# A change to a kernel

A Trainium2 kernel in raw Bass. Each change is traced through the code before it is run; then its result is given, and at the end why.

## The inputs

From the reference program:

~~~python
kernel_name = 'mk_decoder_postln_d1_seqx_r8_6ca796'
~~~

The reference program's inputs, by name, type and shape:

~~~text
x: float32 [32, 128, 128]
ctx_1024: float32 [32, 128, 128]
mask_BxS2_bf0: bool [32, 128]
L0_attn_wq: float32 [128, 128]
L0_attn_wk: float32 [128, 128]
L0_attn_wv: float32 [128, 128]
L0_attn_wo: float32 [128, 128]
L0_xattn_Wq: float32 [128, 128]
L0_xattn_bq: float32 [128]
L0_xattn_Wk: float32 [128, 128]
L0_xattn_bk: float32 [128]
L0_xattn_Wv: float32 [128, 128]
L0_xattn_bv: float32 [128]
L0_ffn_Wr: float32 [8, 128]
L0_ffn_br: float32 [8]
L0_ffn_W1: float32 [8, 512, 128]
L0_ffn_b1: float32 [8, 512]
L0_ffn_W2: float32 [8, 128, 512]
L0_ffn_b2: float32 [8, 128]
L0_ffn_gamma: float32 [128]
L0_ffn_beta: float32 [128]
~~~

## The kernel

This version passes the check below. Parts that the changes do not touch are left out, as marked.

~~~python
from contextlib import ExitStack
import concourse.bass as bass
from concourse import mybir
def decoder_layer(nc, x, ctx_1024, mask, wq, wk, wv, wo, Wq, bq, Wk, bk, Wv, bv,
                  Wr, br, W1, b1, W2, b2, gamma, beta, out):
    F32, BF16, F16 = mybir.dt.float32, mybir.dt.bfloat16, mybir.dt.float16
    U8, U32, I32 = mybir.dt.uint8, mybir.dt.uint32, mybir.dt.int32
    ALU, ACT, AX = mybir.AluOpType, mybir.ActivationFunctionType, mybir.AxisListType
    B, P, D = x.shape
    H, HD = 16, D // 16
    E, F = W1.shape[0], W1.shape[1]
    FC = F // P
    TB = 4
    T = B // TB
    NT = TB * P
    HS = 64
    HR = P // HS
    HG = H // HR
    X_SCALE = 8.0
    HP = 11
# ... lines 21 to 36 stand in the diff
        def sb(name, shape, dt=F32):
            return ctx.enter_context(nc.sbuf_tensor(name, shape, dt))
# ... lines 39 to 43 left out
        def after(eng, s, n):
            eng.wait_ge(s, n + CREDIT)
        def after_dma(eng, s, n):
            eng.wait_ge(s, 16 * (n + CREDIT))
        class Chain:
# ... lines 49 to 53 left out
            def settle(self):
                self.eng.wait_ge(self.s, self.n + self.turn)
# ... lines 56 to 74 left out
        W2_hi = sb("W2_hi", [P, E * FC, D], F16)
        W2_lo = sb("W2_lo", [P, E * FC, D], F16)
# ... lines 77 to 89 left out
        sel = sb("sel", [P, E, P], BF16)
# ... lines 91 to 99 left out
        PS = ctx.enter_context(nc.psum_tensor("PS", [P, 8, 512], F32))
# ... lines 101 to 118 left out
        consts = ctx.enter_context(nc.semaphore("consts"))
        route_consts = ctx.enter_context(nc.semaphore("route_consts"))
# ... lines 121 to 236 left out
        proj_psum = sem("proj_psum")
        qkv_copied = sem("qkv_copied")
# ... lines 239 to 272 left out
        run_first = sb("run_first", [P, 2, E])
# ... lines 274 to 279 left out
        identh = sb("identh", [P, P], F16)
        unit_no = sb("unit_no", [P, NUS[0]])
        units = sb("units", [P, E])
        ends = sb("ends", [P, E])
        past = sb("past", [P, NUS[0], E])
        owner = sb("owner", [P, NUS[0]])
        first_unit = sb("first_unit", [P, NUS[0]])
# ... lines 287 to 314 stand in the diff
        rstd3 = sb("rstd3", [P, 2, TB])
        bn4 = sb("bn4", [P, 2, TB, 6])
# ... lines 317 to 320 left out
        shift3 = sb("shift3", [P, 2, TB])
        shift4 = sb("shift4", [P, 2, TB])
        xT_bias_set = ctx.enter_context(nc.semaphore("xT_bias_set"))
        rows_preset = ctx.enter_context(nc.semaphore("rows_preset"))
        padded = ctx.enter_context(nc.semaphore("padded"))
# ... lines 326 to 341 left out
        count_psum = ctx.enter_context(nc.semaphore("count_psum"))
        count_read = ctx.enter_context(nc.semaphore("count_read"))
        tab_ready = ctx.enter_context(nc.semaphore("tab_ready"))
        unit_in = [ctx.enter_context(nc.semaphore(f"unit_in{n}")) for n in range(XD)]
        ids_ready = ctx.enter_context(nc.semaphore("ids_ready"))
        t_psum = ctx.enter_context(nc.semaphore("t_psum"))
        xuT_ready = ctx.enter_context(nc.semaphore("xuT_ready"))
        h_psum = ctx.enter_context(nc.semaphore("h_psum"))
        h_hi_ready = ctx.enter_context(nc.semaphore("h_hi_ready"))
        h_lo_ready = ctx.enter_context(nc.semaphore("h_lo_ready"))
# ... lines 352 to 358 stand in the diff
        n3_ready = ctx.enter_context(nc.semaphore("n3_ready"))
        shift4_ready = ctx.enter_context(nc.semaphore("shift4_ready"))
        ve3_ready = ctx.enter_context(nc.semaphore("ve3_ready"))
        rstd3_ready = ctx.enter_context(nc.semaphore("rstd3_ready"))
# ... lines 363 to 369 stand in the diff
            return bass.ds(TB * t + i, 1)
        def tile(t):
            return bass.ds(TB * t, TB)
# ... lines 373 to 375 left out
        def turns(eng, lag, body, chain=None, steps=0):
            for u in range(lag):
                body(u, u % 2, lambda l, u=u: 0 <= u - l < T)
            with eng.Fori(0, (T - lag) // 2) as pair:
                if chain:
                    first = chain.n
# ... lines 382 to 391 left out
        def slots(j, side, first, end, by=1):
# ... lines 393 to 416 left out
        def diagonal(b):
            return v_frame[:, b].rearrange("p a (n c) -> p a n c", n=8)[:, :, :, 0:HD + 1]
# ... lines 419 to 425 stand in the diff
            return 0 if t < GROUPS[0][1] else 1
        def unit_group(j):
            return 0 if j < NUS[0] else 1
        def need(eng, s, n):
            if n > 0:
                eng.wait_ge(s, n)
        block = ctx.enter_context(nc.Block())
        def bcast_dma(eng, dst, src, s):
            eng.dma_start(dst, src.rearrange("(a n) -> a n", a=1).broadcast_to((P, src.shape[0]))).then_inc(s, 16)
        @block.sync
        def _(sp):
            for s in counters:
                sp.sem_inc(s, 16 * CREDIT if s in (shuffled, y_in, ctx_in) else CREDIT)
            for n, w in enumerate((wq, wk, wv, wo)):
                sp.dma_start(w_raw[:, n, :], w).then_inc(w_in, 16)
            sp.dma_start(mask8[:], mask).then_inc(w_in, 16)
            sp.dma_start(X[:, 0:TB, :], x[0:TB].rearrange("b s d -> s b d")).then_inc(x0_in, 16)
            sp.dma_start(W1_raw[:], W1.rearrange("e (c p) d -> p (e c) d", p=P)).then_inc(w1_in, 16)
            sp.dma_start(b1_rows[:], b1.rearrange("e (c p) -> (e c) p", p=P)).then_inc(w1_in, 16)
            sp.dma_start(Wr_raw[:], Wr).then_inc(w1_in, 16)
            sp.dma_start(br_col[:], br.rearrange("(e a) -> e a", a=1)).then_inc(w1_in, 16)
            sp.dma_start(W2_raw[:], W2.rearrange("e d f -> d e f")).then_inc(ffn_in, 16)
            for n in range(3):
                sp.dma_start(b2_rep[n * E:(n + 1) * E, :], b2).then_inc(ffn_in, 16)
            sp.dma_start(X[:, TB:B, :], x[TB:B].rearrange("b s d -> s b d")).then_inc(x_in, 16)
            for n, w in enumerate((Wq, Wk, Wv)):
                sp.dma_start(W_raw[:, n, :], w).then_inc(xw_in, 16)
# ... lines 453 to 470 left out
            with sp.Fori(0, T) as t:
                after(sp, cT_psum, t)
                sp.dma_start(cs[:], ctx_1024[tile(t)].rearrange("b s d -> s b d")).then_inc(ctx_in, 16)
            def load_unit(j):
                if j >= XD:
# ... lines 476 to 494 stand in the diff
            for j in range(NUS[0]):
                load_unit(j)
            for t in range(T - 2, T):
                posted_by(sp, t)
# ... lines 499 to 523 stand in the diff
            ch(pool.memset(ident[:], 0.0))
            ch(pool.memset(ident16[:], 0.0))
            ch(pool.memset(sel[:], 1.0))
# ... lines 527 to 529 left out
            for m in (ident, ident16):
                pool.affine_select(out=m[:], in_=m[:], compare_op=ALU.not_equal, fill=1.0, base=0,
                                   pattern=[[-1, P]], channel_multiplier=1).then_inc(consts, 1)
# ... lines 533 to 544 left out
            pool.tensor_tensor(sel[:], bc(diag_sum[:], P), sel[:], ALU.mult).then_inc(consts, 1)
# ... lines 546 to 550 left out
            ch(pool.memset(b2_rows[:], 0.0))
            for g in range(2):
                ch(pool.iota(run_first[:, g, :], pattern=[[CAP[g] // P, E]], base=BASE[g] // P, channel_multiplier=0,
                             allow_small_or_imprecise_dtypes=True))
# ... lines 555 to 561 stand in the diff
            pool.affine_select(out=identh[:], in_=identh[:], compare_op=ALU.not_equal, fill=1.0, base=0,
# ... lines 563 to 569 stand in the diff
                after(pool, x1_ready, u + 1)
# ... lines 571 to 587 left out
            def a_turn(u, parity, there):
                first = isinstance(u, int) and u == 0
                for j in range(TB):
# ... lines 591 to 609 left out
                    if first and j == 2:
                        pool.wait_ge(x_ms, 2)
                        pool.tensor_tensor(rms1[:, TB:B], ssq1[:, TB:B], half[:, TB:B], ALU.pow).then_inc(x_rms, 1)
# ... lines 613 to 623 left out
            def number_rows(t):
# ... lines 625 to 628 left out
                ch(pool.iota(staged[:, t % 2, :, :, D].bitcast(I32), pattern=[[P, TB], [B * P, 2]], base=NT * t,
                             channel_multiplier=1))
                ch.settle()
                pool.wait_ge(spot_ready, t + 1)
                if t == 0:
                    pool.wait_ge(padded, 16 * PADS)
            def post_rows(t, i, a):
                pool.indirect_dma_start(xs[:], bass.IndirectOffsetOnAxis(ap=spot_u[:, t % 2, a, i:i + 1], axis=0),
                                        staged[:, t % 2, i, a, :], None).then_inc(posted[t % 2], 16)
# ... lines 638 to 672 left out
            unrolled_turns(2, b_turn)
# ... lines 674 to 681 stand in the diff
            def add_beta(t):
                pool.wait_ge(y_summed, t + 1)
                pool.tensor_tensor(X[:, TB * t:TB * t + TB, :], X[:, TB * t:TB * t + TB, :],
                                   bet[:].unsqueeze(1).broadcast_to((P, TB, D)), ALU.add).then_inc(x2_beta, 1)
            def center(t):
                invert(t, ve3, rstd3, ve3_ready, rstd3_ready)
                add_beta(t)
            def finish(t):
                invert(t, ve4, rstd4, ve4_ready, rstd4_ready)
            invert_roots(T + 1)
            number_rows(T - 2)
            for i in range(TB):
                for a in range(2):
# ... lines 695 to 709 stand in the diff
            finish(6)
            finish(7)
        @block.tensor
        def _(pe):
# ... lines 714 to 716 left out
            pe.transpose(PS[:, 1, 0:B], mask_f[:], ident[0:B, 0:B]).then_inc(first_psum, 1)
# ... lines 718 to 801 left out
            def score_experts(t):
                pe.wait_ge(xT_ready, t + 1)
                if t == 0:
                    pe.wait_ge(xT_bias_set, 1)
                    pe.wait_ge(route_consts, 6)
# ... lines 807 to 819 left out
            def count(g):
                pe.wait_ge(run_ready, GROUPS[g][1])
                pe.matmul(PS[:, 6, 0:E], ones16[:], run16[:, g, :], start=True, stop=True).then_inc(count_psum, 1)
            def b_turn(u, parity, there):
# ... lines 824 to 829 left out
                def half_scores(a, left, right, used, ready):
                    for g in range(HG // 2):
                        for r in range(HR):
                            rows = slice(HS * r, HS * r + used)
# ... lines 834 to 836 left out
                def route_step(j):
                    if not route_turn(u):
                        return
                    after(pe, qkv_copied, min(TB * u + j, B))
                    if j == 0:
                        turn_tile(u - 3)
                    elif j == 1:
                        score_experts(u - 3)
                    elif j == 3:
                        if u == GROUPS[0][1] + 3:
                            pe.wait_ge(count_read, 1)
                        rank(u - 3)
                for j in range(TB):
                    k = TB * u + j - 1
                    l, i = divmod(j - 3, TB)
# ... lines 852 to 859 left out
                    if there(-l):
# ... lines 861 to 863 left out
                        after(pe, qkv_copied, k)
                        if route_turn(u) and j == 1:
                            pe.wait_ge(xT_ready, u - 2)
                        if route_turn(u) and j == 2:
                            pe.wait_ge(lg_copied, u - 2)
                        if route_turn(u - 1) and j == 0:
                            pe.wait_ge(rank_read, u - 3)
                        pe.matmul(PS[:, 6, 0:D], x1T[:, i, :], W_T[:, 0, :], start=True, stop=True)
                        pe.matmul(PS[:, 6, D:3 * D], cT[:, i, :], W_T[:, 1:3, :].rearrange("p a d -> p (a d)"),
                                  start=True, stop=True).then_inc(proj_psum, 1)
                    if there(-((j - 7) // TB)):
# ... lines 875 to 901 left out
                    def half_shifted(a):
                        l, i = divmod(j - 5, TB)
                        if there(-l):
                            after(pe, qmT_ready, k - 3)
                            after(pe, max_done, 2 * (k - 2) + a + 1 if there(-((j - 3) // TB)) else 2 * B)
                            after(pe, p_ready, 2 * (k - 5) + a + 1)
                            half_scores(a, KT[:, i], QmT[:, i % 2], 6 * HD + 4, scoreT_psum)
                    half_shifted(0)
                    route_step(j)
                    if j == 2 and u == GROUPS[0][1] + 3:
                        count(0)
                    half_outputs(0)
                    l, i = divmod(j - 2, TB)
                    if there(-l):
# ... lines 916 to 931 left out
            after(pe, att_ready, B)
            def turn_over(j):
# ... lines 934 to 966 stand in the diff
                    turn_tile(T - 1)
                elif n == 1:
                    score_experts(T - 1)
                elif n == 2:
                    rank(T - 1)
                elif n == 3:
                    pe.wait_ge(rank_read, T)
                    count(1)
# ... lines 975 to 978 left out
            for j in range(NU):
                if j == NUS[0]:
                    pe.wait_ge(tab_ready, 2)
                owner_of[j] = pe.value_load(unit_tab[0:1, 1, j:j + 1], min_val=0, max_val=E - 1)
# ... lines 983 to 990 stand in the diff
        @block.scalar
        def _(act):
            def x_squares(first, end):
                for b in range(first, end):
# ... lines 995 to 1002 left out
            act.copy(w_intT[:, 2:4, :], wT[:, 2:4, :]).then_inc(w_intT_ready, 1)
            act.wait_ge(x_scaled, 1)
            def scale_rows(dst, src, scale):
                for i in range(TB):
                    last = act.activation(dst(i), src(i), ACT.Copy, scale=scale(i))
                return last
# ... lines 1009 to 1014 left out
            def a_turn(u, parity, there):
                for j in range(TB):
                    k = TB * u + j
                    l, i = divmod(j - 2, TB)
                    if there(-l):
                        after(act, s1_ready, k - 1)
                        after(act, av_prod, k - 3)
                        act.activation(E1[:, i % 2, :], S1d[:, i % 2, :], ACT.Exp,
                                       scale=c_qk[:, batch(u + l, i)]).then_inc(e1_ready, 1)
# ... lines 1024 to 1027 left out
                    if j == 0 and there(0):
                        after(act, xqT_psum, u + 1)
                        after(act, qkv_psum, TB * u)
                        act.copy(xqT[:].rearrange("p a d -> p (a d)"), PS[:, 0, 0:256].bitcast(BF16)).then_inc(xqT_ready, 1)
                    if j == 2 and there(2):
                        after(act, yqT_psum, u - 1)
                        after(act, wo_psum, u - 2)
                        act.copy(yqT[:].rearrange("p a d -> p (a d)"), PS[:, 3, 0:256].bitcast(BF16)).then_inc(yqT_ready, 1)
# ... lines 1036 to 1051 left out
                    if there(0):
# ... lines 1053 to 1055 left out
                        act.copy(qkv[:, j, :], PS[:, 1 + j % 2, 0:3 * D]).then_inc(qkv_ready, 1)
# ... lines 1057 to 1063 left out
                    if j == 3 and there(2):
                        scale_rows(lambda i: X[:, batch(u - 2, i), :], lambda i: z1c[:, i, :],
                                   lambda i: rstd1[:, i:i + 1]).then_inc(x1_ready, 1)
# ... lines 1067 to 1075 stand in the diff
                    if isinstance(u, int) and u == 0 and j == 2:
                        act.wait_ge(small_psum, 1)
                        act.copy(Wr_T[:], PS[:, 3, 64:64 + E])
                        act.copy(W_T[:].rearrange("p a d -> p (a d)"), PS[:, 3, D:4 * D]).then_inc(small_ready, 1)
            turns(act, 2, a_turn)
            after(act, frames_clear, 1)
            def second_norm(u):
                act.wait_ge(shift2_ready, u - 1)
                for i in range(TB):
                    last = act.activation(X[:, TB * (u - 2) + i, :], z2[:, i, :], ACT.Identity, bias=shift2[:, i:i + 1],
                                          scale=rstd2[:, i:i + 1])
                last.then_inc(x2_ready, 1)
            def turned(t):
                act.wait_ge(xT_psum, t + 1)
                need(act, lg_psum, t)
                act.activation(xT[0:D - 1, :], PS[0:D - 1, 6, :], ACT.Copy, scale=X_SCALE).then_inc(xT_ready, 1)
            def high_rows(t):
# ... lines 1093 to 1097 left out
                act.activation(staged_h[:, t % 2, :, :, 0:D - 1],
                               X[:, TB * t:TB * t + TB, 0:D - 1].unsqueeze(2).broadcast_to((P, TB, 2, D - 1)),
                               ACT.Copy, scale=X_SCALE).then_inc(x_hi_ready, 1)
            def second_weight(t):
                act.wait_ge(gap_ready, t + 1)
                need(act, run_ready, t)
                act.activation(eg[:], gap[:], ACT.Exp, scale=1 / X_SCALE).then_inc(eg_ready, 1)
            def b_turn(u, parity, there):
                for j in range(TB):
                    k = TB * u + j - 1
                    if there(-((j - 7) // TB)):
                        after(act, pv_psum, k - 5)
                        act.copy(outT, PS[0:HO, 7, 0:2 * P]).then_inc(outT_ready, 1)
# ... lines 1111 to 1122 left out
                    def half_exp(a):
                        l, i = divmod(j - 5, TB)
                        if there(-l):
                            after(act, scoreT_psum, 2 * (k - 4) + a + 1)
                            act.activation(half_heads(PT[:, i % 2], a), banks(a).rearrange("p r (g q) -> p r g q", q=P),
                                           ACT.Exp, scale=HD ** -0.5).then_inc(p_ready, 1)
# ... lines 1129 to 1144 left out
                    if j == 0 and there(0):
                        after(act, x1T_psum, u + 1)
                        after(act, proj_psum, TB * u)
                        act.copy(x1T[:].rearrange("p a d -> p (a d)"), PS[:, 4, :]).then_inc(x1T_ready, 1)
                        after(act, cT_psum, u + 1)
                        act.copy(cT[:].rearrange("p a d -> p (a d)"), PS[:, 5, :]).then_inc(cT_ready, 1)
                    if route_turn(u) and j == 1:
                        high_rows(u - 3)
                    if route_turn(u) and j == 2:
                        second_weight(u - 3)
# ... lines 1155 to 1209 stand in the diff
            normalise_again(6)
            normalise_again(7)
        @block.vector
        def _(dve):
# ... lines 1214 to 1221 left out
            dve.tensor_reduce(w_abs[:], w_raw[:], AX.X, ALU.add, apply_absolute_value=True).then_inc(w_sums_ready, 1)
# ... lines 1223 to 1225 left out
            dve.tensor_scalar(ssq1[:, 0:TB], ssq1[:, 0:TB], 1.0 / D, 1e-6, ALU.mult, ALU.add).then_inc(x_ms, 1)
# ... lines 1227 to 1332 left out
            def a_turn(u, parity, there):
                first = isinstance(u, int) and u == 0
# ... lines 1335 to 1435 left out
            def pick_experts(t):
                dve.wait_ge(lg_psum, t + 1)
                if t == 0:
                    dve.wait_ge(route_consts, 6)
                dve.tensor_copy(lg[:].rearrange("p a e -> p (a e)"), PS[:, 6, 0:TB * E]).then_inc(lg_copied, 1)
                dve.wait_ge(lg_copied, t + 1)
                dve.memset(spare[:], 0.0)
                for i in range(TB):
                    step(dve.max(top[:, i, :], lg[:, i, :]))
                settle()
                dve.tensor_tensor(gap[:], top[:, :, 1], top[:, :, 0], ALU.subtract).then_inc(gap_ready, 1)
                for i in range(TB):
                    step(dve.max_index(topi[:, i, :], top[:, i, :], lg[:, i, :]))
                settle()
                step(dve.tensor_copy(topf[:], topi[:]))
                settle()
                for a in range(2):
                    step(dve.tensor_tensor(oh[:, a], eiota[:], topf[:, :, a:a + 1].broadcast_to((P, TB, E)),
                                           ALU.is_equal))
                settle()
                dve.tensor_tensor(mask16[:], oh[:, 0], oh[:, 1], ALU.add).then_inc(pick_ready, 1)
            def place_rows(t):
                run = run16[:, group_of(t), :]
                dve.wait_ge(x_hi_ready, t + 1)
                dve.scalar_tensor_tensor(staged_h[:, t % 2, :, 0, D:2 * D - 1], X[:, TB * t:TB * t + TB, 0:D - 1], X_SCALE,
                                         staged_h[:, t % 2, :, 0, 0:D - 1], ALU.mult, ALU.subtract).then_inc(x_lo_ready, 1)
                dve.wait_ge(pick_ready, t + 1)
                step(dve.tensor_reduce(picked[:], mask16[:].rearrange("p a e -> p e a"), AX.X, ALU.add))
                dve.wait_ge(eg_ready, t + 1)
                step(dve.tensor_scalar(eg1[:], eg[:], 1.0, None, ALU.add))
                settle()
                step(dve.reciprocal(w_first[:], eg1[:]))
                settle()
                step(dve.tensor_scalar(staged[:, t % 2, :, 0, D + 1], w_first[:], o_scale[:], None, ALU.mult))
                step(dve.scalar_tensor_tensor(staged[:, t % 2, :, 1, D + 1], w_first[:], o_scale[:], eg[:], ALU.mult, ALU.mult))
                dve.wait_ge(rank_psum, t + 1)
                dve.tensor_tensor(oh_spot[:], oh[:], PS[:, 6, 0:TB * E].rearrange("p (a e) -> p a e", a=TB).unsqueeze(1)
                                  .broadcast_to((P, 2, TB, E)), ALU.mult).then_inc(rank_read, 1)
                dve.tensor_tensor(run, run, picked[:], ALU.add).then_inc(run_ready, 1)
                dve.wait_ge(rank_read, t + 1)
                step(dve.tensor_reduce(spot[:], oh_spot[:], AX.X, ALU.add))
                settle()
                dve.tensor_copy(spot_u[:, t % 2], spot[:]).then_inc(spot_ready, 1)
            def schedule(g):
                n = NUS[g]
                numbers, firsts = unit_no[:, 0:n], first_unit[:, 0:n]
                own, used, rows, pasts = owner[:, 0:n], in_use[:, 0:n], row_f[:, 0:n], past[:, 0:n, :]
# ... lines 1483 to 1494 stand in the diff
                step(dve.tensor_tensor(pasts, numbers.unsqueeze(2).broadcast_to((P, n, E)), ends_all, ALU.is_ge))
                settle()
                step(dve.tensor_reduce(own, pasts, AX.X, ALU.add))
# ... lines 1498 to 1500 left out
                step(dve.tensor_reduce(firsts, pasts, AX.X, ALU.max))
                step(dve.tensor_scalar(used, own, E - 0.5, None, ALU.is_lt))
# ... lines 1503 to 1509 stand in the diff
                step(dve.tensor_tensor(rows, rows, used, ALU.mult))
                step(dve.tensor_scalar(own, own, E - 1.0, None, ALU.min))
                settle()
                step(dve.tensor_scalar(rows, rows, float(UNUSED), None, ALU.add))
# ... lines 1514 to 1516 left out
            def b_turn(u, parity, there):
                for j in range(TB):
# ... lines 1519 to 1526 left out
                    if there(-l):
# ... lines 1528 to 1532 left out
                        dve.tensor_tensor(qk_f[:, i % 2], p[:, 0:2], b_qkv[:, 0:2], ALU.add).then_inc(qkv_copied, 1)
# ... lines 1534 to 1576 left out
            def keep_ids(j):
# ... lines 1578 to 1594 stand in the diff
                need(dve, n3_ready, t - 1)
                norm_stats(z, bn3[:, t % 2], mv3[:, t % 2], ve3[:, t % 2], ve3_ready)
            def center(t):
                dve.wait_ge(rstd3_ready, t + 1)
# ... lines 1599 to 1605 stand in the diff
                settle()
                step(dve.tensor_tensor(z, z, X[:, TB * t:TB * t + TB, :], ALU.add))
                settle()
                need(dve, o4_ready, t - 1)
                norm_stats(z, bn4[:, t % 2], mv4[:, t % 2], ve4[:, t % 2], ve4_ready)
            def finish(t):
                dve.wait_ge(rstd4_ready, t + 1)
                dve.scalar_tensor_tensor(shift4[:, t % 2], mv4[:, t % 2, :, 0], -1.0, rstd4[:, t % 2], ALU.mult, ALU.mult
                                         ).then_inc(shift4_ready, 1)
            second_stats(T + 1)
# ... lines 1616 to 1644 stand in the diff
            finish(5)
            scale_rows(6)
            center(7)
# ... lines 1648 to 1668 left out
~~~

## The check

Each version is built for the chip and then run in the instruction-level simulator with its race detector on. The run must end, and the outputs must be finite and agree with the reference within bounds. A version can fail by a data race, a semaphore race, a deadlock, NaN or inf, wrong values, a read of memory that it has not written, or a refusal by the build. The simulator fills memory that was never written with NaN and refuses most reads of bytes that still belong to an earlier tile. The race detector takes semaphore waits and drains, with what follows from them, as order. Queue order serves between TensorE's matmuls and transposes, except in the row-tile case below; on another engine it does not order a compute instruction's write after an earlier compute instruction's read, whatever the distance. It also counts as data races, when nothing orders them, two engines on one PSUM bank and 32-partition quadrant, reads included; two matmuls from different row tiles of one tiling mode into one bank and quadrant; and two Pool instructions in which different Q7 cores both read or both write the same 16 partitions, the cores being counted from each operand's start partition. A wait on an engine's compute instruction covers its earlier compute instructions. Most reads of SBUF or PSUM bytes last written under another tensor's name are refused, padding included.

## Change 1, to the kernel above

~~~diff
--- before.py
+++ after.py
@@ -21,16 +21,18 @@
     NEG = -1e30
     ROUND = 1.5 * 2.0 ** 23
     A_STEPS = 98
-    GROUPS = ((0, 5), (5, T))
+    GROUPS = ((0, 4), (4, T))
+    U = 2 * P
     CAP = [NT * (end - first) for first, end in GROUPS]
     BASE = [E * NT * first for first, end in GROUPS]
-    NUS = [2 * NT * (end - first) // P + E - 1 for first, end in GROUPS]
+    NUS = [2 * NT * (end - first) // U + E - 1 for first, end in GROUPS]
     NU = sum(NUS)
     UNUSED = E * B * P
-    RW = D + 2
-    XD, OD = 8, 4
-    FIRST_FINAL = NUS[0] + 10
-    PADS = TB
+    RW = D + 16
+    PR = 8
+    XD, OD = 5, 3
+    FIRST_FINAL = NUS[0] + 5
+    PADS = TB + 1
     CREDIT = 16
     ctx = ExitStack()
     with ctx:
@@ -287,28 +289,28 @@
         in_use = sb("in_use", [P, NUS[0]])
         row_f = sb("row_f", [P, NUS[0]])
         unit_tab = sb("unit_tab", [P, 2, NU], I32)
-        ids = sb("ids", [P, XD, 1], I32)
-        unused_ids = sb("unused_ids", [P, NU], I32)
-        pad = sb("pad", [P, RW])
+        ids = sb("ids", [P, XD, 2], I32)
+        unused_ids = sb("unused_ids", [P, NU, 2], I32)
+        pad = sb("pad", [P, PR, RW])
         b2_rows = sb("b2_rows", [P, D], BF16)
         b2_sum = sb("b2_sum", [3 * E, 2, D], BF16)
         part_of = sb("part_of", [P, 3])
-        xs = nc.dram_tensor("xs", [E * B * P + P, RW], F32, kind="Internal").ap()
-        ys = nc.dram_tensor("ys", [2 * B * P + NU * P, D], F32, kind="Internal").ap()
+        xs = nc.dram_tensor("xs", [E * B * P + U, RW], F32, kind="Internal").ap()
+        ys = nc.dram_tensor("ys", [2 * B * P + NU * U, D], F32, kind="Internal").ap()
         old = Y[:].rearrange("p a b -> p (a b)")
         n_staged = 2 * TB * 2 * RW
         staged = old[:, 0:n_staged].rearrange("p (n i a r) -> p n i a r", n=2, i=TB, a=2)
         staged_h = staged.bitcast(F16)
-        xu = [old[:, n_staged + RW * n:n_staged + RW * (n + 1)] for n in range(XD)]
+        xu = [old[:, n_staged + 2 * RW * n:n_staged + 2 * RW * (n + 1)].rearrange("p (s r) -> p s r", s=2) for n in range(XD)]
         floats = W1_raw[:].rearrange("p a b -> p (a b)")
         halves = floats.bitcast(F16)
-        ou = [floats[:, D * n:D * (n + 1)] for n in range(OD)]
-        xuT = [halves[:, 2 * D * OD + 2 * P * n:2 * D * OD + 2 * P * (n + 1)] for n in range(2)]
-        h_hi, h_lo = ([halves[:, 2048 + F * n:2048 + F * (n + 1)].rearrange("p (c t) -> p c t", c=FC)
-                       for n in part] for part in (range(0, 3), range(3, 6)))
+        ou = [floats[:, 2 * D * n:2 * D * (n + 1)].rearrange("p (s d) -> p s d", s=2) for n in range(OD)]
+        xuT = [halves[:, 1536 + 2 * U * n:1536 + 2 * U * (n + 1)].rearrange("p (a t) -> p a t", a=2) for n in range(2)]
+        h_hi, h_lo = ([halves[:, 4096 + FC * U * n:4096 + FC * U * (n + 1)].rearrange("p (c t) -> p c t", c=FC)
+                       for n in part] for part in ((0, 1), (2, 3)))
         rows2 = W2_raw[:].rearrange("p a b -> p (a b)")
-        zb = [rows2[:, NT * n:NT * (n + 1)].rearrange("p (i d) -> p i d", i=TB) for n in range(5)]
-        yb = [rows2[:, NT * n:NT * (n + 1)].rearrange("p (i d) -> p i d", i=TB) for n in range(5, 8)]
+        zb = [rows2[:, NT * n:NT * (n + 1)].rearrange("p (i d) -> p i d", i=TB) for n in range(4)]
+        yb = [rows2[:, NT * n:NT * (n + 1)].rearrange("p (i d) -> p i d", i=TB) for n in range(4, 8)]
         bn3 = sb("bn3", [P, 2, TB, 6])
         mv3 = sb("mv3", [P, 2, TB, 2])
         ve3 = sb("ve3", [P, 2, TB])
@@ -352,7 +354,7 @@
         o_psum = ctx.enter_context(nc.semaphore("o_psum"))
         ou_ready = ctx.enter_context(nc.semaphore("ou_ready"))
         sent = [ctx.enter_context(nc.semaphore(f"sent{n}")) for n in range(OD)]
-        yrow_in = [ctx.enter_context(nc.semaphore(f"yrow_in{n}")) for n in range(3)]
+        yrow_in = [ctx.enter_context(nc.semaphore(f"yrow_in{n}")) for n in range(4)]
         y_summed = ctx.enter_context(nc.semaphore("y_summed"))
         x2_beta = ctx.enter_context(nc.semaphore("x2_beta"))
         shift3_ready = ctx.enter_context(nc.semaphore("shift3_ready"))
@@ -363,7 +365,7 @@
         ve4_ready = ctx.enter_context(nc.semaphore("ve4_ready"))
         rstd4_ready = ctx.enter_context(nc.semaphore("rstd4_ready"))
         o4_ready = ctx.enter_context(nc.semaphore("o4_ready"))
-        stored = [ctx.enter_context(nc.semaphore(f"stored{n}")) for n in range(5)]
+        stored = [ctx.enter_context(nc.semaphore(f"stored{n}")) for n in range(4)]
         def bc(ap, n):
             return ap.unsqueeze(2).broadcast_to((ap.shape[0], ap.shape[1], n))
         def batch(t, i):
@@ -419,7 +421,7 @@
         def route_turn(u):
             return 0 <= u - 3 < T - 1
         def sent_by(eng, j):
-            eng.wait_ge(sent[j % OD], 16 * (j // OD + 1))
+            eng.wait_ge(sent[j % OD], 32 * (j // OD + 1))
         def posted_by(eng, t):
             eng.wait_ge(posted[t % 2], 16 * 2 * TB * (t // 2 + 1))
         def group_of(t):
@@ -476,19 +478,18 @@
                     sp.wait_ge(ou_ready, j - XD + 1)
                     sp.wait_ge(ids_ready, j - XD + 1)
                 row = sp.value_load(unit_tab[0:1, 0, j:j + 1], min_val=0, max_val=UNUSED)
-                sp.dma_start(xu[j % XD], xs[bass.ds(row, P), :]).then_inc(unit_in[j % XD], 16)
+                sp.dma_start(xu[j % XD], xs[bass.ds(row, U), :].rearrange("(s p) r -> p s r", p=P)).then_inc(unit_in[j % XD], 16)
             def load_rows(t):
-                n = t % 5
-                if t >= 5:
+                n = t % 4
+                if t >= 4:
                     sp.wait_ge(stored[n], 16)
-                need(sp, y_summed, t - 2)
-                for a, buffer in enumerate((zb[n], yb[t % 3])):
+                for a, buffer in enumerate((zb[n], yb[n])):
                     first = B * P * a + NT * t
                     sp.dma_start(buffer, ys[first:first + NT, :].rearrange("(b p) d -> p b d", p=P)
-                                 ).then_inc(yrow_in[t % 3], 16)
+                                 ).then_inc(yrow_in[n], 16)
             def store_tile(t):
                 sp.wait_ge(o4_ready, t + 1)
-                sp.dma_start(out[TB * t:TB * (t + 1)].rearrange("b s d -> s b d"), zb[t % 5]).then_inc(stored[t % 5], 16)
+                sp.dma_start(out[TB * t:TB * (t + 1)].rearrange("b s d -> s b d"), zb[t % 4]).then_inc(stored[t % 4], 16)
             for t in range(GROUPS[0][1] - 2, GROUPS[0][1]):
                 posted_by(sp, t)
             sp.wait_ge(tab_ready, 1)
@@ -499,25 +500,23 @@
             sp.wait_ge(tab_ready, 2)
             for j in range(NUS[0], NU):
                 load_unit(j)
-                if j == NUS[0] + XD:
+                if j == FIRST_FINAL:
                     for n in range(NUS[0] - OD, NUS[0]):
                         sent_by(sp, n)
-                    for t in range(3):
+                    for t in range(4):
                         load_rows(t)
-                if j in (FIRST_FINAL + 6, FIRST_FINAL + 10):
-                    load_rows(3 + (j - FIRST_FINAL - 6) // 4)
-                if j in (FIRST_FINAL + 14, FIRST_FINAL + 18):
-                    store_tile((j - FIRST_FINAL - 14) // 4)
+                if j >= FIRST_FINAL + 11 and (j - FIRST_FINAL - 11) % 4 == 0:
+                    store_tile((j - FIRST_FINAL - 11) // 4)
+            for t in range((NU - FIRST_FINAL - 12) // 4 + 1, 4):
+                store_tile(t)
             for n in range(NU - OD, NU):
                 sent_by(sp, n)
-            for t in range(2, 5):
+            for t in range(4, T):
+                load_rows(t)
+            for t in range(4, T):
                 store_tile(t)
-            for t in range(5, T):
-                load_rows(t)
-            for t in range(5, T):
-                store_tile(t)
-            for n in range(5):
-                sp.wait_ge(stored[n], 16 * (2 if n + 5 < T else 1))
+            for n in range(4):
+                sp.wait_ge(stored[n], 16 * 2)
         @block.gpsimd
         def _(pool):
             ch = Chain(pool, pool_chain)
@@ -555,7 +554,7 @@
             ch.settle()
             pool.memset(xT[3 * P // 4:P, :], X_SCALE).then_inc(xT_bias_set, 1)
             pool.wait_ge(xT_bias_set, 1)
-            pool.iota(pad[:, D:D + 1].bitcast(I32), pattern=[[0, 1]], base=2 ** 20, channel_multiplier=0
+            pool.iota(pad[:, :, D].bitcast(I32), pattern=[[0, PR]], base=2 ** 20, channel_multiplier=0
                       ).then_inc(pad_ready, 1)
             pool.affine_select(out=tri16[:], in_=tri16[:], compare_op=ALU.is_gt, fill=0.0, base=0,
                                pattern=[[1, P]], channel_multiplier=-1).then_inc(route_consts, 1)
@@ -563,7 +562,7 @@
                                pattern=[[-1, P]], channel_multiplier=1).then_inc(route_consts, 1)
             pool.memset(ones16[:], 1.0).then_inc(route_consts, 1)
             pool.tensor_copy(run16[:], run_first[:]).then_inc(route_consts, 1)
-            pool.iota(unused_ids[:], pattern=[[P, NU]], base=2 * B * P, channel_multiplier=1).then_inc(route_consts, 1)
+            pool.iota(unused_ids[:], pattern=[[U, NU], [P, 2]], base=2 * B * P, channel_multiplier=1).then_inc(route_consts, 1)
             pool.iota(unit_no[:], pattern=[[1, NUS[0]]], base=0, channel_multiplier=0,
                       allow_small_or_imprecise_dtypes=True).then_inc(route_consts, 1)
             def stage_x(u):
@@ -674,8 +673,9 @@
             def send(j):
                 pool.wait_ge(ids_ready, j + 1)
                 pool.wait_ge(ou_ready, j + 1)
-                pool.indirect_dma_start(ys[:], bass.IndirectOffsetOnAxis(ap=ids[:, j % XD, :].bitcast(U32), axis=0),
-                                        ou[j % OD], None).then_inc(sent[j % OD], 16)
+                for s in range(2):
+                    pool.indirect_dma_start(ys[:], bass.IndirectOffsetOnAxis(ap=ids[:, j % XD, s:s + 1].bitcast(U32), axis=0),
+                                            ou[j % OD][:, s, :], None).then_inc(sent[j % OD], 16)
             def invert(t, ve, rstd, was_ready, ready):
                 pool.wait_ge(was_ready, t + 1)
                 pool.tensor_tensor(rstd[:, t % 2], ve[:, t % 2], half[:, 0:TB], ALU.pow).then_inc(ready, 1)
@@ -695,15 +695,17 @@
                     post_rows(T - 2, i, a)
             for j in range(NU):
                 send(j)
-                if j == 6:
+                if j == 5:
                     number_rows(T - 1)
-                if 6 <= j < 30 and j % 3 == 0:
-                    post_rows(T - 1, (j - 6) // 6, (j - 6) // 3 % 2)
-                if j >= FIRST_FINAL - 1 and (j - FIRST_FINAL + 1) % 4 == 0 and (j - FIRST_FINAL + 1) // 4 < 5:
+                if 5 <= j < 5 + 2 * TB:
+                    post_rows(T - 1, (j - 5) // 2, (j - 5) % 2)
+                if j >= FIRST_FINAL - 1 and (j - FIRST_FINAL + 1) % 4 == 0 and (j - FIRST_FINAL + 1) // 4 < 4:
                     center((j - FIRST_FINAL + 1) // 4)
-                if j >= FIRST_FINAL + 2 and (j - FIRST_FINAL - 2) % 4 == 0 and (j - FIRST_FINAL - 2) // 4 < 5:
+                if j >= FIRST_FINAL + 2 and (j - FIRST_FINAL - 2) % 4 == 0 and (j - FIRST_FINAL - 2) // 4 < 4:
                     finish((j - FIRST_FINAL - 2) // 4)
+            center(4)
             center(5)
+            finish(4)
             center(6)
             finish(5)
             center(7)
@@ -934,33 +936,37 @@
                 pe.wait_ge(unit_in[j % XD], 16 * (j // XD + 1))
                 need(pe, xuT_ready, j)
                 rows = xu[j % XD].bitcast(F16)
+                turned = PS[:, 7, 0:U].bitcast(F16).rearrange("p (a s t) -> p a s t", a=2, s=2)
                 for part in range(2):
-                    last = pe.transpose(PS[:, 7, part * 64:(part + 1) * 64].bitcast(F16), rows[:, part * D:(part + 1) * D],
-                                        identh[:])
+                    for s in range(2):
+                        last = pe.transpose(turned[:, part, s, :], rows[:, s, part * D:(part + 1) * D], identh[:])
                 last.then_inc(t_psum, 1)
             def up(j, e):
                 pe.wait_ge(xuT_ready, j + 1)
-                need(pe, h_lo_ready, j - 3)
-                x_hi, x_lo = xuT[j % 2][:, 0:P], xuT[j % 2][:, P:2 * P]
+                need(pe, h_lo_ready, 2 * (j - 1))
+                x_hi, x_lo = xuT[j % 2][:, 0, :], xuT[j % 2][:, 1, :]
                 for c in range(FC):
-                    h = PS[:, j % 4, c * P:(c + 1) * P]
+                    h = PS[:, 2 * (j % 2) + c // 2, (c % 2) * U:(c % 2 + 1) * U]
                     w_hi = W1_hi[:].rearrange("p (e c) f -> p e c f", e=E)[:, bass.ds(e, 1), c, :]
                     w_lo = W1_lo[:].rearrange("p (e c) f -> p e c f", e=E)[:, bass.ds(e, 1), c, :]
                     pe.matmul(h, w_hi, x_hi, start=True, stop=False)
                     pe.matmul(h, w_hi, x_lo, start=False, stop=False)
                     last = pe.matmul(h, w_lo, x_hi, start=False, stop=True)
-                last.then_inc(h_psum, 1)
+                    if c % 2:
+                        last.then_inc(h_psum, 1)
             def down(j, e):
-                pe.wait_ge(h_lo_ready, j + 1)
+                pe.wait_ge(h_lo_ready, 2 * (j + 1))
                 need(pe, ou_ready, j - 1)
-                o = PS[:, 4 + j % 2, 0:D]
-                pe.matmul(o, sel[:, bass.ds(e, 1), :], b2_rows[:], start=True, stop=False)
-                for c in range(FC):
-                    w_hi = W2_hi[:].rearrange("p (e c) d -> p e c d", e=E)[:, bass.ds(e, 1), c, :]
-                    w_lo = W2_lo[:].rearrange("p (e c) d -> p e c d", e=E)[:, bass.ds(e, 1), c, :]
-                    pe.matmul(o, h_hi[j % 3][:, c, :], w_hi, start=False, stop=False)
-                    pe.matmul(o, h_lo[j % 3][:, c, :], w_hi, start=False, stop=False)
-                    last = pe.matmul(o, h_hi[j % 3][:, c, :], w_lo, start=False, stop=(c == FC - 1))
+                for s in range(2):
+                    o = PS[:, 4 + j % 2, s * D:(s + 1) * D]
+                    tokens = slice(s * P, (s + 1) * P)
+                    pe.matmul(o, sel[:, bass.ds(e, 1), :], b2_rows[:], start=True, stop=False)
+                    for c in range(FC):
+                        w_hi = W2_hi[:].rearrange("p (e c) d -> p e c d", e=E)[:, bass.ds(e, 1), c, :]
+                        w_lo = W2_lo[:].rearrange("p (e c) d -> p e c d", e=E)[:, bass.ds(e, 1), c, :]
+                        pe.matmul(o, h_hi[j % 2][:, c, tokens], w_hi, start=False, stop=False)
+                        pe.matmul(o, h_lo[j % 2][:, c, tokens], w_hi, start=False, stop=False)
+                        last = pe.matmul(o, h_hi[j % 2][:, c, tokens], w_lo, start=False, stop=(c == FC - 1))
                 last.then_inc(o_psum, 1)
             def route_last(n):
                 if n == 0:
@@ -983,8 +989,8 @@
                 up(j, owner_of[j])
                 if j + 2 < NU:
                     turn_over(j + 2)
-                if 2 <= j < 10 and j % 2 == 0:
-                    route_last((j - 2) // 2)
+                if 2 <= j < 6:
+                    route_last(j - 2)
                 if j > 0:
                     down(j - 1, owner_of[j - 1])
             down(NU - 1, owner_of[NU - 1])
@@ -1067,9 +1073,14 @@
                     if isinstance(u, int) and u == 1:
                         if j == 0:
                             act.wait_ge(pad_ready, 1)
-                        first, end = E * B * j // TB, E * B * (j + 1) // TB + (1 if j == TB - 1 else 0)
-                        act.dma_start(xs[P * first:P * end, :].rearrange("(r p) d -> p r d", p=P),
-                                      pad[:].unsqueeze(1).broadcast_to((P, end - first, RW))).then_inc(padded, 16)
+                        blocks = E * B // PR // TB
+                        act.dma_start(xs[P * PR * blocks * j:P * PR * blocks * (j + 1), :].rearrange(
+                            "(n p r) d -> p n (r d)", p=P, r=PR),
+                            pad[:].rearrange("p r d -> p (r d)").unsqueeze(1).broadcast_to((P, blocks, PR * RW))
+                            ).then_inc(padded, 16)
+                        if j == TB - 1:
+                            act.dma_start(xs[UNUSED:UNUSED + U, :].rearrange("(p r) d -> p (r d)", p=P),
+                                          pad[:, 0:U // P, :].rearrange("p r d -> p (r d)")).then_inc(padded, 16)
                     if isinstance(u, int) and u == 0 and j == 1:
                         act.wait_ge(x_in, 16)
                         x_squares(TB, B)
@@ -1155,55 +1166,54 @@
                     if there(2) and j == 3 and u != T + 1:
                         second_norm(u)
             unrolled_turns(2, b_turn)
-            def turn_copy(j):
-                act.wait_ge(t_psum, j + 1)
-                need(act, h_psum, j - 1)
-                act.copy(xuT[j % 2], PS[:, 7, 0:P].bitcast(F16)).then_inc(xuT_ready, 1)
-            def h_high(j):
-                act.wait_ge(h_psum, j + 1)
-                need(act, o_psum, j - 2)
-                act.activation(h_hi[j % 3].rearrange("p a b -> p (a b)"), PS[:, j % 4, :], ACT.Relu).then_inc(h_hi_ready, 1)
+            def h_high(j, q):
+                act.wait_ge(h_psum, 2 * j + q + 1)
+                need(act, o_psum, j - 1)
+                act.activation(h_hi[j % 2][:, 2 * q:2 * q + 2, :].rearrange("p a b -> p (a b)"),
+                               PS[:, 2 * (j % 2) + q, :], ACT.Relu).then_inc(h_hi_ready, 1)
             def unit_out(j):
                 act.wait_ge(o_psum, j + 1)
                 if j >= OD:
                     sent_by(act, j - OD)
-                act.activation(ou[j % OD], PS[:, 4 + j % 2, 0:D], ACT.Copy, scale=xu[j % XD][:, D + 1:D + 2]
-                               ).then_inc(ou_ready, 1)
+                for s in range(2):
+                    last = act.activation(ou[j % OD][:, s, :], PS[:, 4 + j % 2, s * D:(s + 1) * D], ACT.Copy,
+                                          scale=xu[j % XD][:, s, D + 1:D + 2])
+                last.then_inc(ou_ready, 1)
             def normalise(t):
                 act.wait_ge(shift3_ready, t + 1)
                 for i in range(TB):
-                    last = act.activation(zb[t % 5][:, i, :], zb[t % 5][:, i, :], ACT.Identity, bias=shift3[:, t % 2, i:i + 1],
+                    last = act.activation(zb[t % 4][:, i, :], zb[t % 4][:, i, :], ACT.Identity, bias=shift3[:, t % 2, i:i + 1],
                                           scale=rstd3[:, t % 2, i:i + 1])
                 last.then_inc(n3_ready, 1)
             def normalise_again(t):
                 act.wait_ge(shift4_ready, t + 1)
                 for i in range(TB):
-                    last = act.activation(zb[t % 5][:, i, :], zb[t % 5][:, i, :], ACT.Identity, bias=shift4[:, t % 2, i:i + 1],
+                    last = act.activation(zb[t % 4][:, i, :], zb[t % 4][:, i, :], ACT.Identity, bias=shift4[:, t % 2, i:i + 1],
                                           scale=rstd4[:, t % 2, i:i + 1])
                 last.then_inc(o4_ready, 1)
             second_norm(T + 1)
-            turn_copy(0)
-            turn_copy(1)
             for j in range(NU):
-                h_high(j)
-                if j + 2 < NU:
-                    turn_copy(j + 2)
+                for q in range(2):
+                    h_high(j, q)
                 if j == 2:
                     turned(T - 1)
                 if j == 3:
                     high_rows(T - 1)
-                if j == 5:
+                if j == 4:
                     second_weight(T - 1)
                 if j > 0:
                     unit_out(j - 1)
                 t, n = divmod(j - FIRST_FINAL, 4)
-                if 0 <= t < 5 and n == 2:
+                if 0 <= t < 4 and n == 2:
                     normalise(t)
-                if 0 <= t - 1 < 5 and n == 1:
+                if 0 <= t - 1 < 4 and n == 1:
                     normalise_again(t - 1)
             unit_out(NU - 1)
+            for t in range((NU - FIRST_FINAL - 2) // 4, 4):
+                normalise_again(t)
+            normalise(4)
+            normalise(5)
             normalise_again(4)
-            normalise(5)
             normalise(6)
             normalise_again(5)
             normalise(7)
@@ -1483,12 +1493,12 @@
                 ends_all = ends[:].unsqueeze(1).broadcast_to((P, n, E))
                 tab = slice(sum(NUS[0:g]), sum(NUS[0:g + 1]))
                 dve.wait_ge(count_psum, g + 1)
-                dve.tensor_scalar(units[:], PS[:, 6, 0:E], 1.0 / P, (P - 1.0) / P - 0.5 + 0.5 / P, ALU.mult, ALU.add
+                dve.tensor_scalar(units[:], PS[:, 6, 0:E], 1.0 / U, (U - 1.0) / U - 0.5 + 0.5 / U, ALU.mult, ALU.add
                                   ).then_inc(count_read, 1)
                 dve.wait_ge(count_read, g + 1)
                 step(dve.tensor_scalar(units[:], units[:], ROUND, -ROUND, ALU.add, ALU.add))
                 settle()
-                step(dve.tensor_tensor(units[:], units[:], run_first[:, g, :], ALU.subtract))
+                step(dve.scalar_tensor_tensor(units[:], run_first[:, g, :], -0.5, units[:], ALU.mult, ALU.add))
                 settle()
                 step(dve.tensor_tensor_scan(ends[:], ones[:, 0:E], units[:], 0.0, ALU.mult, ALU.add))
                 settle()
@@ -1503,7 +1513,7 @@
                 settle()
                 step(dve.tensor_tensor(firsts, numbers, firsts, ALU.subtract))
                 settle()
-                step(dve.tensor_scalar(firsts, firsts, float(P), float(BASE[g] - UNUSED), ALU.mult, ALU.add))
+                step(dve.tensor_scalar(firsts, firsts, float(U), float(BASE[g] - UNUSED), ALU.mult, ALU.add))
                 settle()
                 step(dve.scalar_tensor_tensor(rows, own, float(CAP[g]), firsts, ALU.mult, ALU.add))
                 settle()
@@ -1578,17 +1588,22 @@
                 dve.wait_ge(unit_in[j % XD], 16 * (j // XD + 1))
                 if j >= XD:
                     sent_by(dve, j - XD)
-                dve.tensor_tensor(ids[:, j % XD, :], xu[j % XD][:, D:D + 1].bitcast(I32), unused_ids[:, j:j + 1], ALU.min
+                dve.tensor_tensor(ids[:, j % XD, :], xu[j % XD][:, :, D].bitcast(I32), unused_ids[:, j, :], ALU.min
                                   ).then_inc(ids_ready, 1)
-            def h_low(j):
-                dve.wait_ge(h_hi_ready, j + 1)
-                dve.scalar_tensor_tensor(h_lo[j % 3].rearrange("p a b -> p (a b)"), PS[:, j % 4, :], 0.0,
-                                         h_hi[j % 3].rearrange("p a b -> p (a b)"),
+            def turn_copy(j):
+                dve.wait_ge(t_psum, j + 1)
+                need(dve, h_psum, 2 * (j - 1))
+                dve.tensor_copy(xuT[j % 2].rearrange("p a t -> p (a t)"), PS[:, 7, 0:U].bitcast(F16)).then_inc(xuT_ready, 1)
+            def h_low(j, q):
+                dve.wait_ge(h_hi_ready, 2 * j + q + 1)
+                dve.scalar_tensor_tensor(h_lo[j % 2][:, 2 * q:2 * q + 2, :].rearrange("p a b -> p (a b)"),
+                                         PS[:, 2 * (j % 2) + q, :], 0.0,
+                                         h_hi[j % 2][:, 2 * q:2 * q + 2, :].rearrange("p a b -> p (a b)"),
                                          ALU.max, ALU.subtract).then_inc(h_lo_ready, 1)
             def sum_rows(t):
-                z = zb[t % 5]
-                dve.wait_ge(yrow_in[t % 3], 16 * 2 * (t // 3 + 1))
-                step(dve.tensor_tensor(z, z, yb[t % 3], ALU.add))
+                z = zb[t % 4]
+                dve.wait_ge(yrow_in[t % 4], 16 * 2 * (t // 4 + 1))
+                step(dve.tensor_tensor(z, z, yb[t % 4], ALU.add))
                 settle()
                 dve.tensor_tensor(z, z, X[:, TB * t:TB * t + TB, :], ALU.add).then_inc(y_summed, 1)
                 dve.wait_ge(y_summed, t + 1)
@@ -1599,7 +1614,7 @@
                 dve.scalar_tensor_tensor(shift3[:, t % 2], mv3[:, t % 2, :, 0], -1.0, rstd3[:, t % 2], ALU.mult, ALU.mult
                                          ).then_inc(shift3_ready, 1)
             def scale_rows(t):
-                z = zb[t % 5]
+                z = zb[t % 4]
                 dve.wait_ge(n3_ready, t + 1)
                 step(dve.tensor_tensor(z, z, gam[:].unsqueeze(1).broadcast_to((P, TB, D)), ALU.mult))
                 dve.wait_ge(x2_beta, t + 1)
@@ -1616,29 +1631,37 @@
             second_norm(T + 1)
             for j in range(2):
                 keep_ids(j)
+                turn_copy(j)
             for j in range(NU):
-                h_low(j)
+                for q in range(2):
+                    h_low(j, q)
                 if j + 2 < NU:
                     keep_ids(j + 2)
+                    turn_copy(j + 2)
+                if j == 3:
+                    pick_experts(T - 1)
                 if j == 4:
-                    pick_experts(T - 1)
+                    place_rows(T - 1)
                 if j == 6:
-                    place_rows(T - 1)
-                if j == 8:
                     schedule(1)
                 t, n = divmod(j - FIRST_FINAL, 4)
-                if 0 <= t < 5 and n == 0:
+                if 0 <= t < 4 and n == 0:
                     sum_rows(t)
-                if 0 <= t < 5 and n == 2:
+                if 0 <= t < 4 and n == 2:
                     center(t)
-                if 0 <= t < 5 and n == 3:
+                if 0 <= t < 4 and n == 3:
                     scale_rows(t)
-                if 0 <= t - 1 < 5 and n == 1:
+                if 0 <= t - 1 < 4 and n == 1:
                     finish(t - 1)
-            finish(4)
+            for t in range((NU - FIRST_FINAL - 2) // 4, 4):
+                finish(t)
+            sum_rows(4)
             sum_rows(5)
+            center(4)
+            scale_rows(4)
             sum_rows(6)
             center(5)
+            finish(4)
             scale_rows(5)
             sum_rows(7)
             center(6)
~~~

### Trace

1. Diff in order.
- Constants: GROUPS splits at 4, U=256, RW=144, PR=8, XD=5, OD=3, PADS=5.
- Buffers: `ids`, `unused_ids`, `pad`, `xs`, `ys` reshaped; `xu` re-cut in Y, `ou`/`xuT`/`h_hi`/`h_lo` in W1_raw, `zb`/`yb` in W2_raw.
- Semaphores: `yrow_in` and `stored` have 4 each; `sent` steps by 32.
- SP: 256-row loads, new final placement. Pool: pad iota, unused ids, two sends per unit, posts at j 5..12.
- PE: bank 7 takes 4 transposes; `up` uses bank pairs; `down` writes two halves of bank 4 or 5; `route_last` at 2..5.
- ACT: pad DMAs, half-unit `h_high`. DVE: `turn_copy`, `h_low` halves, schedule in units of U, new tail.

2. Sizes. The visible shapes imply D=128, T=8, B=32, FC=4, E=8. NUS=[23,23], NU=46, FIRST_FINAL=28. `staged` takes 16*144=2304 floats and `xu` 5*288=1440, ending at 3744. Y's declaration is left out; B*D=4096 would hold it. In W1_raw (4096 floats = 8192 halves): `ou` ends at half 1536, `xuT` at 2560, `h` runs 4096..8192. `zb` and `yb` fill 8*512=4096 floats of W2_raw. No overlap. SBUF growth: `pad` +4088 bytes, scratch shrinks by about 1.5 KB; the total cannot be formed.

3. Is all of `xs` padded? blocks=256/8/4=8, so each j covers 8192 rows and four cover 32768; the extra DMA covers UNUSED..UNUSED+256. Five increments of 16 match `16 * PADS`. The memset of `pad` is in left-out lines. `post_rows` now also reads columns D+2..D+15 of `staged`, which no printed line writes under that view; they are Y's own bytes. Y's writers are left out, and no consumer uses those columns.

4. Ids. Unused ids run from 8192 to 8192+46*256-1, the last row of `ys`. All values are under 2^24, so the min is exact. `ids[:, j % XD, s:s+1]` gives one index per partition.

5. Schedule arithmetic. `run_first` sums over 128 partitions to BASE+CAP*e; divided by 256 this is 0.5*run_first, which the new `-0.5` multiply removes. The rounding term is (255/256)-0.5+0.5/256, a ceiling. CAP=2048 is a multiple of 256, so units stay inside their expert's region.

6. Expert phase PSUM. `up(j)` waits for `h_lo_ready` 2(j-1), so unit j-2's banks are read. ACT reads bank 2*(j%2)+q after `h_psum` 2j+q+1; DVE follows on `h_hi_ready`. `h_hi` is rewritten after `o_psum` j-1, which covers down(j-2). `down` has two start=True groups in one bank, one after the other: per the Trainium skill's PSUM page the second start clears bits, not data, and the first group is finished. Bank 7 is rewritten after `xuT_ready` j. These close.

7. Could the expert phase deadlock? PE j=3 does score_experts(7) after ACT's `turned` at 2; DVE picks at 3. PE ranks at 4; DVE places at 4, with eg from ACT 4 and x_hi from ACT 3. PE counts at 5, DVE schedules at 6. `load_unit(5)` waits for ou 1. At j=23, `tab_ready` 2 is long set. Pool's center(0) after send(27) meets DVE sum_rows(0) at 28, whose keep_ids(30) needs only sent 25. Finish(3) and normalise_again(3) fall on j=45, stores 0 and 1 on 39 and 43, the rest after. The tail 4..7 reloads slots after `stored[n]` 16. No cycle is found.

8. The group split also moves code that the diff does not print: `if j == 2 and u == GROUPS[0][1] + 3: count(0)`. It formerly fell on u=8 and now falls on u=7. Which neighbours does it have there? count(0) writes `PS[:, 6, 0:E]`. DVE's schedule(0) waits for `count_psum` 1 and reads `PS[:, 6, 0:E]`, then increments `count_read`.

9. Projections write the same bank: `pe.matmul(PS[:, 6, 0:D], x1T...)`. With k=TB*u+j-1, batch 31 is issued at u=8, j=0. At the old u=8, j=2 none followed. At u=7, j=2 gives batch 29, and j=3 gives batch 30 right after count(0).

10. What holds the j=3 projection? `after(pe, qkv_copied, k)` with k=30: route_step(2) already waited for min(4*7+2, 32)=30 before count(0), so this adds nothing. The extra guards are j==1 (`xT_ready`), j==2 (`lg_copied`) and j==0 (`rank_read`); each protects one earlier use of bank 6. None is for j==3. `pe.wait_ge(count_read, 1)` stands in route_step under j==3, and route_step(j) is called after the projection in the body. So it protects rank(4), not projection 30.

11. Could another wait imply the read? Between count(0) and projection 30 stand half_outputs, the j-2 transposes, and left-out lines 852-859, 861-863 and 916-931. The place of schedule(0) in DVE's b_turn is left out too. A PE wait on a DVE result issued after schedule(0) would order it. The printed waits before the projection concern earlier batches; no printed one carries count_read.

12. The consequence: PE's matmul writes bank 6 on all quadrants, while DVE's read of the count there is unordered against it. That is write-after-read and the PSUM bank conflict at once, and the count could be overwritten by projection values. Queue order on PE covers only PE's own two matmuls.

13. The waits on `posted` with the new split: SP waits for t=2 and t=3 at 256; tile 4 also posts to slot 0. Whether number_rows waits for tile 2's posts first is in lines 625-628, left out; slot reuse already required such a wait.

14. Weighing. The unit pipeline closes in the printed lines. The open fault is bank 6 at u=7, where count(0) is now followed by projection 30 with `count_read` awaited only later. It is met in the attention phase, before any unit runs. Hidden waits could order it by accident, and a hidden place of schedule(0) ahead of the qkv copy would hang instead. The forecast is a data race.

Verdict before the run: it fails with a data race (chance of passing: 30 in 100).

### Result

The version failed with a data race.

~~~text
PsumBankConflict: PSUM bank conflict (core 0): DVE READ(PS) and the earlier PE WRITE(PS) both use PSUM bank 6, partitions 0-31, and nothing orders them: the earlier instruction is PE instruction #3166 and engine DVE is only synchronized with PE instructions through #3116.
Prior Instruction I-6201 :  PE Matmult out=[dt.float32@PS_set+3200:[[4096, 128], [1, 256]]] in=[dt.float32@W_T_set+128:[[384, 128], [1, 256]], dt.float32@cT_set+256:[[512, 128], [1, 128]]] start_tensor_calc=True stop_tensor_calc=True tile_size=(128, 128) tile_position=(0, 0)  update:S[proj_psum]++1
Current Instruction I-15654 : DVE TensorScalarPtr wait:S[count_psum]>=1 out=[dt.float32@units_set:[[8, 128], [1, 8]]] in=[dt.float32@PS_set+3072:[[4096, 128], [1, 8]], 0.00390625, 0.498046875] op0=AluOpType.mult reverse0=False op1=AluOpType.add reverse1=False apply_transpose=False is_tensor_scalar_addr=False is_scalar_tensor_tensor=False is_tensor_tensor_scan=False negate_second_output=False  update:S[count_read]++1
~~~

## Trying a fix

Steps 8 to 12 found it: PE #3166 is batch 30's `cT` matmul (`cT_set+256` is i=2; `PS_set+3200` is bank 6, column D). `schedule(0)` reads `PS_set+3072`, synchronized only through #3116. The projection must first wait for `count_read`; rank's wait comes too late.

~~~diff
--- before.py
+++ after.py
@@ -869,4 +869,6 @@
                         if route_turn(u) and j == 2:
                             pe.wait_ge(lg_copied, u - 2)
+                        if u == GROUPS[0][1] + 3 and j == 3:
+                            pe.wait_ge(count_read, 1)
                         if route_turn(u - 1) and j == 0:
                             pe.wait_ge(rank_read, u - 3)
~~~

Both matmuls of projection 30 now follow the DVE read that posts `count_read`, and batch 31 follows them on PE. A deadlock is unlikely: the message shows that the read depends on PE only through #3116, before #3166. No buffer or count changes. `count(1)` already waits for `rank_read` and meets no later projection. The main risk is a fault in the unit phase or tail that this stop hid; their printed waits close, which favours a pass. Chance of passing: 77 in 100.

The patched version passed the check.

The run bears out the placement: the build, the race check and the values pass, and DVE's read comes without a hang; it was not run on a chip. The patch cures the fault. The message fixes i=2 but not the turn, and the line that sets `i` for the projection is left out; the pass bears out u=7, since the added wait acts in that turn alone. Projection 30 gives up its overlap with DVE's read of the counts, which the shared bank forbids. The older `count_read` wait before `rank(u - 3)` remains, already met. No printed place needs the same mend.

## Why change 1 failed

The deciding rule, two engines on one PSUM bank and quadrant, comes from the check and from the Trainium skill's PSUM page: such accesses must be ordered even at disjoint columns. Before the change `count(0)` fell at u=8, after batch 31 had gone out at j=0. The next printed writer of bank 6 was `rank`, behind its `count_read` wait.

The fault is real on a chip: where the write and the read meet in time, the collision raises an error and the read mostly returns wrong data. The companion matmul into `PS[:, 6, 0:D]` can also overwrite the counts before DVE reads them.

The trace in hindsight. Right cause. Steps 8 to 10 decided it, and they hold. Step 1 is loose where it says that `down` writes two halves of bank 4 or 5: `s * D:(s + 1) * D` covers columns 0 to 255 of 512, so the two halves of the unit take two quarters of the bank. Recounting gives 23+23=46 units, `xu` ending at 3744, +4088 bytes for `pad`, and j=45 for finish(3).

The failing run settles the doubt of step 11: no left-out wait orders the read. Step 11's "the j-2 transposes" rested on left-out lines, as did step 14's possible hang and step 13's slot reuse. The patched version's pass shows no fault in the unit pipeline within the simulator, and no hang there or at `schedule(0)`.

To carry over. When a constant moves a step to another turn of a pipelined loop, list the accesses to its PSUM bank and quadrants that now fall near it, reads included, and check that every two of them on different engines are ordered.
